# A change to a kernel

A Trainium2 kernel in Tile. Each change is traced through the code before it is run; then its result is given, and at the end why.

## The inputs

The reference program's inputs, by name, type and shape:

~~~text
x: float32 [4, 8, 512, 512]
L0_conv_Wq: float32 [512, 512]
L0_conv_bnq_g: float32 [512]
L0_conv_bnq_b: float32 [512]
L0_conv_bnq_m: float32 [512]
L0_conv_bnq_v: float32 [512]
L0_conv_Wk: float32 [512, 512]
L0_conv_bnk_g: float32 [512]
L0_conv_bnk_b: float32 [512]
L0_conv_bnk_m: float32 [512]
L0_conv_bnk_v: float32 [512]
L0_conv_Wv: float32 [512, 512]
L0_conv_bnv_g: float32 [512]
L0_conv_bnv_b: float32 [512]
L0_conv_bnv_m: float32 [512]
L0_conv_bnv_v: float32 [512]
L0_conv_Wp: float32 [512, 512]
L0_conv_bnp_g: float32 [512]
L0_conv_bnp_b: float32 [512]
L0_conv_bnp_m: float32 [512]
L0_conv_bnp_v: float32 [512]
L0_conv_bias_table: float32 [1023, 8]
L0_conv_gate_scale: float32 [512]
L0_conv_gate_shift: float32 [512]
L1_conv_w: float32 [8, 1, 13, 13]
L2_conv_weight: float32 [8, 8, 3, 3]
L2_conv_bias: float32 [8]
L3_conv_weight: float32 [8, 8, 3, 3]
L3_conv_bias: float32 [8]
~~~

## The kernel

This version passes the check below. Parts that the changes do not touch are left out, as marked.

~~~python
import math
from contextlib import ExitStack
import numpy as np
import concourse.bass as bass
import concourse.tile as tile
from concourse import bass_isa, mybir
from concourse._compat import with_exitstack
from concourse.masks import make_identity
F32 = mybir.dt.float32
BF16 = mybir.dt.bfloat16
F16 = mybir.dt.float16
F32R = mybir.dt.float32r
AF = mybir.ActivationFunctionType
ALU = mybir.AluOpType
AX = mybir.AxisListType
PSUM = bass.MemoryType.PSUM
P = 128
T, B, N, D, H = 4, 8, 512, 512, 8
DH = D // H
NC = N // P
G = 4
PAIR = B // G
EPS = 1e-5
MAX_Q = 127.0
ROUND = 12582912.0
K1, R1 = 13, 6
PH, NV = 4, D // 4
W1_IN, W1_OUT = 28, 16
W1_N = N // W1_OUT
X1_R, X1_U = N + 2 * R1, (D + 2 * R1) // PH
SHIFTS = 4
K1_P, M1 = W1_IN * PH, W1_OUT * PH
# ... lines 33 to 36 left out
BN = [f"L0_conv_bn{n}_{s}" for n in "qkvp" for s in "gbmv"]
COLS = BN + ["L0_conv_gate_scale", "L0_conv_gate_shift"]
# ... lines 39 to 46 left out
    same = (group[:, None] == group[None, :]).astype(np.float32)
# ... lines 48 to 54 left out
    c128 = np.concatenate(
        [block, same, ind, mask2.reshape(P, -1), eye.reshape(P, -1)], 1
    )
# ... lines 58 to 62 left out
def network(ctx: ExitStack, tc: tile.TileContext, i: dict, out: bass.AP):
    nc = tc.nc
    x_in = i["x"]
    x1d = [[tc.dram_tile([X1_R, PH * X1_U], F32, name=f"x1_{t}_{b}") for b in range(B)] for t in range(T)]
    x2d = [tc.dram_tile([B * N, D], F32, name=f"x2_{t}") for t in range(T)]
    const = ctx.enter_context(tc.tile_pool(name="const", bufs=1))
    small = ctx.enter_context(tc.tile_pool(name="small", bufs=2))
    n_c = i["c128"].shape[1] - SHIFTS * M1
    c128 = const.tile([P, n_c], F32, name="c128")
    nc.sync.dma_start(c128, i["c128"][:, :n_c])
    at = 0
    def part(n):
        nonlocal at
        at += n
        return c128[:, at - n : at]
    block, same, ind = part(P), part(P), part(G)
    mask2 = part(W2_N * 2)
    ident = const.tile([P, P], F32, name="ident")
    make_identity(nc, ident)
    n_half = PAIR * N * 2
    avg = const.tile([P, P], F32, name="avg")
    nc.vector.memset(avg, 1.0 / n_half)
    avg_quarter = const.tile([P, P], F32, name="avg_quarter")
    nc.vector.memset(avg_quarter, 0.5 / n_half)
    avg_same = const.tile([P, P], F32, name="avg_same")
    nc.vector.tensor_scalar_mul(avg_same, same, 1.0 / n_half)
    neg_half = const.tile([P, 4 * G], F32, name="neg_half")
    nc.vector.memset(neg_half, -0.5)
    def group_stats(stats, n_groups, n, mask, weights, psum, name, n_each=D // 2):
        mean, m2 = stats[:, :, :, 1], stats[:, :, :, 2]
        gs = [P, n_groups]
        buf = small.tile([P, n_groups, n], F32, tag="gbuf", name=f"gbuf_{name}")
        part_sum = small.tile(gs, F32, tag="gsum", name=f"gsum_{name}")
        m = small.tile(gs, F32, tag="gmean", name=f"gmean_{name}")
        r = small.tile(gs, F32, tag="grstd", name=f"grstd_{name}")
        masks = mask.unsqueeze(1).to_broadcast([P, n_groups, n]) if mask is not None else None
        def over_partitions(src):
            nc.vector.tensor_reduce(part_sum, src, AX.X, ALU.add)
            ps = psum.tile(gs, F32, tag="misc", name=f"gps_{name}")
            nc.tensor.matmul(ps, lhsT=weights, rhs=part_sum, start=True, stop=True)
            return ps
        if mask is None:
            nc.vector.tensor_copy(m, over_partitions(mean))
        else:
            nc.vector.tensor_mul(buf, mean, masks)
            nc.vector.tensor_copy(m, over_partitions(buf))
        nc.vector.tensor_sub(buf, mean, m.unsqueeze(2).to_broadcast([P, n_groups, n]))
        nc.vector.tensor_mul(buf, buf, buf)
        nc.vector.scalar_tensor_tensor(
            buf, m2, 1.0 / n_each, buf, op0=ALU.mult, op1=ALU.add
        )
        if mask is not None:
            nc.vector.tensor_mul(buf, buf, masks)
        nc.vector.tensor_scalar_add(r, over_partitions(buf), EPS)
        nc.gpsimd.tensor_tensor(r, r, neg_half[:, :n_groups], op=ALU.pow)
        return m, r
    st1 = [const.tile([P, T, PAIR, NC, 2, 6], F32, name=f"st1_{g}") for g in range(G)]
    band1d = tc.dram_tile([K1_P, B * SHIFTS * M1], F32, name="band1d")
    with ExitStack() as s:
        layer0(s, tc, i, x_in, x1d, ident, block, avg, group_stats, st1, band1d)
    late = ctx.enter_context(tc.tile_pool(name="late", bufs=1))
    st2 = late.tile([P, T, B, W1_N // 2 // N_PS1, 6], F32, name="st2")
    hi = late.tile([P, T, B], F32, name="hi")
    lo = late.tile([P, T, B], F32, name="lo")
# ... lines 127 to 132 left out
def layer0(s, tc, i, x_in, x1d, ident, block, avg, group_stats, st1, band1d):
    nc = tc.nc
    half_scale = 0.5 / math.sqrt(D)
    ps_mm = s.enter_context(tc.tile_pool(name="ps_mm", bufs=2, space=PSUM))
    ps_b = s.enter_context(tc.tile_pool(name="ps_b", bufs=2, space=PSUM))
    ps_1 = s.enter_context(tc.tile_pool(name="ps_1", bufs=1, space=PSUM))
    wpool = s.enter_context(tc.tile_pool(name="w0", bufs=1))
    wT = {}
    for n in "vkq":
        wT[n] = wpool.tile([P, NC, D], F32, name=f"w_{n}")
        nc.scalar.dma_start(wT[n], i[f"wT_{n}"].rearrange("(c p) e -> p c e", p=P))
    cols = wpool.tile([P, len(COLS), NC], F32, name="cols")
    nc.scalar.dma_start(cols.rearrange("p a b -> p (a b)"), i["cols"])
    wpT = [wpool.tile([P, NC, D], F32R, name=f"wp_{j}") for j in range(2)]
    toep = [wpool.tile([P, H, NC * P + N - P], BF16, name=f"toep_{j}") for j in range(3)]
    c_twice = {n: wpool.tile([P, D], F32, name=f"c2_{n}") for n in "vkp"}
    a_half = wpool.tile([P, 4, NC], F32, name="a_half")
    c_half = wpool.tile([P, 4, NC], F32, name="c_half")
    with ExitStack() as s1:
        bands1(s1, tc, i, band1d, ps_mm)
    with tc.tile_pool(name="prep", bufs=2) as prep:
        def split(dst, src, n):
            rest = prep.tile([P, n], F32, tag="rest", name="rest")
            nc.scalar.copy(dst[0], src)
            nc.vector.tensor_sub(rest, src, dst[0])
            nc.scalar.copy(dst[1], rest)
            nc.vector.tensor_sub(rest, rest, dst[1])
            nc.scalar.copy(dst[2], rest)
        bn = cols[:, :16, :].rearrange("p (n s) c -> p n s c", s=4)
        neg_half = prep.tile([P, 4, NC], F32, name="nh0", bufs=1)
        nc.vector.memset(neg_half, -0.5)
        nc.vector.tensor_scalar_add(a_half, bn[:, :, 3, :], EPS)
        nc.gpsimd.tensor_tensor(a_half, a_half, neg_half, op=ALU.pow)
        nc.vector.tensor_mul(a_half, a_half, bn[:, :, 0, :])
        wp32 = prep.tile([P, NC, D], F32, name="wp32", bufs=1)
        nc.scalar.dma_start(wp32, i["wT_p"].rearrange("(c p) e -> p c e", p=P))
        gate_scale, gate_shift = cols[:, 16, :], cols[:, 17, :]
        shift = ps_1.tile([P, NC], F32, tag="misc", name="shift")
        for e in range(NC):
            for k in range(NC):
                nc.tensor.matmul(
                    shift[:, e : e + 1],
                    lhsT=wp32[:, k, e * P : (e + 1) * P],
                    rhs=gate_shift[:, k : k + 1],
                    start=k == 0,
                    stop=k == NC - 1,
                )
        nc.vector.tensor_scalar_mul(c_half, bn[:, :, 2, :], -1.0)
        nc.vector.tensor_add(c_half[:, 3, :], c_half[:, 3, :], shift)
        nc.vector.tensor_mul(c_half, c_half, a_half)
        nc.vector.tensor_add(c_half, c_half, bn[:, :, 1, :])
        nc.vector.tensor_scalar_mul(c_half, c_half, 0.5)
        nc.vector.tensor_scalar_mul(a_half, a_half, 0.5)
        ones = prep.tile([P, P], F32, name="ones", bufs=1)
        nc.vector.memset(ones, 1.0)
        def along_free(cols):
            ps = ps_mm.tile([P, D], F32, tag="mm", name="ps_free")
            for c in range(NC):
                diag = prep.tile([P, P], F32, tag="diag", name="diag")
                nc.vector.tensor_scalar_mul(diag, ident, cols[:, c : c + 1])
                nc.tensor.matmul(
                    ps[:, c * P : (c + 1) * P], lhsT=ones, rhs=diag, start=True, stop=True
                )
            return ps
        def phases(x):
            return x.rearrange("p (v g) -> p g v", g=PH)
        for n in "vk":
            j = "qkvp".index(n)
            scale = along_free(a_half[:, j, :])
            for k in range(NC):
                nc.vector.tensor_mul(wT[n][:, k, :], wT[n][:, k, :], scale)
            nc.scalar.mul(c_twice[n], along_free(c_half[:, j, :]), 2.0)
        nc.scalar.mul(
            c_twice["p"].rearrange("p (g v) -> p g v", g=PH), phases(along_free(c_half[:, 3, :])), 2.0
        )
        scale = prep.tile([P, D], F32, name="scale_p", bufs=1)
        nc.scalar.copy(scale, along_free(a_half[:, 3, :]))
        for k in range(NC):
            wp = prep.tile([P, D], F32, tag="wp_k", name="wp_k")
            nc.vector.scalar_tensor_tensor(
                wp.rearrange("p (g v) -> p g v", g=PH), phases(wp32[:, k, :]),
                gate_scale[:, k : k + 1], phases(scale), op0=ALU.mult, op1=ALU.mult,
            )
            nc.scalar.copy(wpT[0][:, k, :], wp)
            nc.vector.tensor_sub(wp, wp, wpT[0][:, k, :].bitcast(F32))
            nc.scalar.copy(wpT[1][:, k, :], wp)
        n_u = toep[0].shape[2]
        table = i["table"]
        for h in range(H):
            hankel = prep.tile([P, n_u], F32, tag="hankel", name=f"hankel_{h}")
            nc.scalar.dma_start(
                hankel, bass.AP(table.tensor, h * (2 * N - 1), [[1, P], [1, n_u]])
            )
            split([w[:, h, :] for w in toep], hankel[:, ::-1], n_u)
    xp = s.enter_context(tc.tile_pool(name="x0", bufs=10))
    sp = s.enter_context(tc.tile_pool(name="s0", bufs=3))
    x1p = s.enter_context(tc.tile_pool(name="x1p", bufs=2))
    state = s.enter_context(tc.tile_pool(name="state", bufs=1))
    work = s.enter_context(tc.tile_pool(name="work", bufs=1))
    h_of = {n: state.tile([P, NC, N], F32, name=f"h_{n}") for n in "qkvop"}
    def load_stats(g, t, pair, stats):
        xt = x_in[t, g * PAIR + pair].rearrange("(c p) w -> p c w", p=P)
        for c in range(NC):
            xs = sp.tile([P, D], F32, tag="xs", name=f"xs_{g}_{t}_{pair}_{c}")
            nc.sync.dma_start(xs, xt[:, c, :])
            nc.vector.bn_stats(stats[:, t, pair, c, :], xs)
    def new_stats(g):
        return sp.tile([P, T, PAIR, NC, 6], F32, tag="st0", name=f"st0_{g}", bufs=2)
    def load_x(b, t):
        got = []
        for c in range(NC):
            xt = xp.tile([P, D], F32, tag="x", name=f"x_{b}_{t}_{c}")
            nc.sync.dma_start(xt, x_in[t, b, c * P : (c + 1) * P, :])
            got.append(xt)
        return got
    def fire(v, h, t, c_col, spikes):
        nc.vector.tensor_scalar(spikes, v, 1.0, None, op0=ALU.is_ge)
        if t < T - 1:
            nc.vector.scalar_tensor_tensor(v, v, 1.0, v, op0=ALU.is_lt, op1=ALU.mult)
            if c_col is None:
                nc.scalar.mul(h, v, 0.5)
            else:
                nc.scalar.activation(h, v, AF.Identity, bias=c_col, scale=0.5)
    def neuron_q(ps, c, t, spikes):
        a_col, c_col = a_half[:, 0, c : c + 1], c_half[:, 0, c : c + 1]
        h = h_of["q"][:, c, :]
        v = work.tile([P, N], F32, tag="v", name="v_q", bufs=3)
        if t == 0:
            nc.vector.tensor_scalar(v, ps, a_col, c_col, op0=ALU.mult, op1=ALU.add)
        else:
            nc.vector.scalar_tensor_tensor(v, ps, a_col, h, op0=ALU.mult, op1=ALU.add)
        fire(v, h, t, c_col, spikes)
    def potential(ps, n, c, t):
        before = c_twice[n] if t == 0 else h_of[n][:, c, :]
        v = work.tile([P, D], F32, tag="v", name=f"v_{n}", bufs=3)
        nc.vector.scalar_tensor_tensor(v, before, 0.5, ps, op0=ALU.mult, op1=ALU.add)
        return v
    def keep(v, n, c, t):
        if t < T - 1:
            h = h_of[n][:, c, :]
            nc.vector.scalar_tensor_tensor(h, v, 1.0, v, op0=ALU.is_lt, op1=ALU.mult)
            nc.gpsimd.tensor_add(h, h, c_twice[n])
    def transposed(xt, t, m, r):
        xn = []
        for k in range(NC):
            ps = ps_1.tile([P, N], F32, tag="xT", name="ps_xT", bufs=2)
            for c in range(NC):
                nc.tensor.transpose(
                    ps[:, c * P : (c + 1) * P], xt[c][:, k * P : (k + 1) * P], ident
                )
            xk = work.tile([P, N], F32, tag="xn", name="xn", bufs=4)
            nc.vector.tensor_scalar(
                xk, ps, m[:, t : t + 1], r[:, t : t + 1], op0=ALU.subtract, op1=ALU.mult
            )
            xn.append(xk)
        return xn
    def project_in(xn, t):
        got = {
            "q": work.tile([P, NC, N], F16, tag="q", name="q"),
            "k": work.tile([P, NC, D], BF16, tag="k", name="k"),
            "v": work.tile([P, NC, D], BF16, tag="vtok", name="vtok"),
        }
        for n in "vk":
            for c in range(NC):
                ps = ps_mm.tile([P, D], F32, tag="mm", name="ps_in")
                for k in range(NC):
                    nc.tensor.matmul(
                        ps, lhsT=xn[k][:, c * P : (c + 1) * P], rhs=wT[n][:, k, :],
                        start=k == 0, stop=k == NC - 1,
                    )
                v = potential(ps, n, c, t)
                nc.vector.tensor_scalar(got[n][:, c, :], v, 1.0, None, op0=ALU.is_ge)
                keep(v, n, c, t)
        for e in range(NC):
            ps = ps_mm.tile([P, N], F32, tag="mm", name="ps_in")
            for k in range(NC):
                nc.tensor.matmul(
                    ps, lhsT=wT["q"][:, k, e * P : (e + 1) * P], rhs=xn[k],
                    start=k == 0, stop=k == NC - 1,
                )
            neuron_q(ps, e, t, got["q"][:, e, :])
        return got
    def attend(got, t):
        q, k, v = got["q"], got["k"], got["v"]
        kv = ps_1.tile([P, NC, P], F32, tag="misc", name="ps_kv")
        for j in range(NC):
            cut = slice(j * P, (j + 1) * P)
            for c in range(NC):
                nc.tensor.matmul(
                    kv[:, j, :], lhsT=k[:, c, cut], rhs=v[:, c, cut],
                    start=c == 0, stop=c == NC - 1,
                )
        kvb = work.tile([P, NC, P], F16, tag="kvb", name="kvb")
        nc.vector.tensor_mul(kvb, kv, block.unsqueeze(1).to_broadcast([P, NC, P]))
        spikes = work.tile([P, NC, N], F32R, tag="so", name="so")
        for j in range(NC):
            pa = ps_1.tile([P, N], F32, tag="pa", name="ps_a")
            pb = ps_b.tile([P, N], F32, tag="pb", name="ps_b")
            nc.tensor.matmul(pa, lhsT=kvb[:, j, :], rhs=q[:, j, :], start=True, stop=True)
            for c in range(NC):
                u = P * (NC - 1 - c)
                for z in range(3):
                    for two in range(2):
                        h = 2 * j + two
                        nc.tensor.matmul(
                            pb[two * DH : (two + 1) * DH, :],
                            lhsT=v[:, c, h * DH : (h + 1) * DH],
                            rhs=toep[z][:, h, u : u + N],
                            start=c == 0 and z == 0,
                            stop=c == NC - 1 and z == 2,
                        )
            h = h_of["o"][:, j, :]
            w = work.tile([P, N], F32, tag="v", name="v_o", bufs=3)
            if t == 0:
                nc.scalar.mul(w, pa, half_scale)
            else:
                nc.vector.scalar_tensor_tensor(
                    w, pa, half_scale, h, op0=ALU.mult, op1=ALU.add
                )
            nc.vector.scalar_tensor_tensor(w, pb, 0.5, w, op0=ALU.mult, op1=ALU.add)
            fire(w, h, t, None, spikes[:, j, :])
        return spikes
    def project_out(so, xt, b, t):
        dst = x1d[t][b]
        last = D + 2 * R1 - 1
        for c in range(NC):
            ps = ps_mm.tile([P, D], F32, tag="mm", name="ps_out")
            for k in range(NC):
                for z in range(2):
                    nc.tensor.matmul(
                        ps, lhsT=so[:, k, c * P : (c + 1) * P], rhs=wpT[z][:, k, :],
                        start=k == 0 and z == 0, stop=k == NC - 1 and z == 1,
                    )
            v = potential(ps, "p", c, t)
            x1 = x1p.tile([P, PH, X1_U], F32, tag="x1", name=f"x1s_{b}_{t}_{c}")
            by_phase = xt[c].rearrange("p (v g) -> p g v", g=PH)
            for z in range(2):
                f, u = (2 * z + R1) % PH, (2 * z + R1) // PH
                own = x1[:, f : f + 2, u : u + NV]
                two = slice(2 * z, 2 * z + 2)
                nc.vector.scalar_tensor_tensor(
                    own, v.rearrange("p (g v) -> p g v", g=PH)[:, two, :], 1.0,
                    by_phase[:, two, :], op0=ALU.is_ge, op1=ALU.add,
                )
                nc.vector.bn_stats(st1[b // PAIR][:, t, b % PAIR, c, z, :], own)
            keep(v, "p", c, t)
            for f in range(PH):
                right = D + R1 + (f - R1 - D) % PH
                for first, end, mirror in ((f, R1, 2 * R1), (right, last + 1, 2 * (last - R1))):
                    n = len(range(first, end, PH))
                    u, fm, um = first // PH, (mirror - first) % PH, (mirror - first) // PH
                    nc.gpsimd.tensor_copy(
                        x1[:, f, u : u + n], x1[:, fm, um - n + 1 : um + 1][:, ::-1]
                    )
            flat = x1.rearrange("p f u -> p (f u)")
            at = R1 + c * P
            nc.gpsimd.dma_start(dst[at : at + P, :], flat)
            for n in range(R1):
                if c == 0:
                    nc.sync.dma_start(dst[n : n + 1, :], flat[R1 - n : R1 - n + 1, :])
                if c == NC - 1:
                    row = P - 1 - R1 + n
                    nc.sync.dma_start(dst[X1_R - 1 - n : X1_R - n, :], flat[row : row + 1, :])
    steps = [(b, t) for b in range(B) for t in range(T)]
    stats = new_stats(0)
    for t in range(T):
        for pair in range(PAIR):
            load_stats(0, t, pair, stats)
    xs = {0: load_x(*steps[0]), 1: load_x(*steps[1])}
    norm = group_stats(
        stats.rearrange("p t b c (h z) -> p t (b c h) z", z=3), T, PAIR * NC * 2, None, avg,
        ps_1, "x0",
    )
    got = project_in(transposed(xs[0], steps[0][1], *norm), steps[0][1])
    for n, (b, t) in enumerate(steps):
        g, in_group = divmod(n, PAIR * T)
        if g + 1 < G and in_group < PAIR * T - 1:
            if in_group == 0:
                stats = new_stats(g + 1)
                load_stats(g + 1, 0, 0, stats)
            load_stats(g + 1, *divmod(in_group + 1, PAIR), stats)
        if n + 2 < len(steps):
            xs[n + 2] = load_x(*steps[n + 2])
        if n + 1 < len(steps):
            if (n + 1) % (PAIR * T) == 0:
                norm = group_stats(
                    stats.rearrange("p t b c (h z) -> p t (b c h) z", z=3), T, PAIR * NC * 2,
                    None, avg, ps_1, f"x0_{g + 1}",
                )
            xn = transposed(xs[n + 1], steps[n + 1][1], *norm)
        so = attend(got, t)
        if n + 1 < len(steps):
            got = project_in(xn, steps[n + 1][1])
        project_out(so, xs.pop(n), b, t)
def bands1(s, tc, i, band1d, psum):
    nc = tc.nc
    pool = s.enter_context(tc.tile_pool(name="b1", bufs=1))
    c13 = pool.tile([K1, i["c13"].shape[1]], F32, name="c13")
    nc.scalar.dma_start(c13, i["c13"])
    w1 = pool.tile([K1, B, K1 + 2 * (PH - 1)], F32, name="w1")
    nc.vector.memset(w1, 0.0)
    taps = w1[:, :, PH - 1 : PH - 1 + K1]
    nc.scalar.dma_start(taps, i["w1"].rearrange("k (c d) -> k c d", c=B))
    band = pool.tile([K1_P, B, SHIFTS, M1], F32, name="band1")
    n_r = 4
    n_s = SHIFTS * PH
    c13 = c13.rearrange("k (f j) -> k f j", f=PH)
    for r0 in range(0, W1_OUT, n_r):
        ps = psum.tile([K1_P, n_r, B, n_s], F32, tag="mm", name="ps_band")
        for r in range(r0, r0 + n_r):
            at = (W1_OUT - 1 - r) * PH
            for f in range(PH):
                nc.tensor.matmul(
                    ps[:, r - r0, :, :].rearrange("p c z -> p (c z)"),
                    lhsT=c13[:, f, at : at + K1_P],
                    rhs=w1[:, :, f : f + n_s],
                    start=f == 0,
                    stop=f == PH - 1,
                )
        for z in range(SHIFTS):
            copy = nc.vector.tensor_copy if z % 2 else nc.scalar.copy
            copy(
                band[:, :, z, r0 * PH : (r0 + n_r) * PH].rearrange("p c (r o) -> p c r o", o=PH),
                ps[:, :, :, z * PH : (z + 1) * PH].rearrange("p r c o -> p c r o")[:, :, :, ::-1],
            )
    nc.scalar.dma_start(band1d, band.rearrange("p c s m -> p (c s m)"))
def layer1(s, tc, i, x1d, x2d, avg, group_stats, st1, st2, hi, lo, band1d):
    nc = tc.nc
    ps_c = s.enter_context(tc.tile_pool(name="ps_c", bufs=4, space=PSUM))
    ps_1 = s.enter_context(tc.tile_pool(name="ps_2", bufs=1, space=PSUM))
    xp = s.enter_context(tc.tile_pool(name="x1", bufs=3))
    op = s.enter_context(tc.tile_pool(name="o1", bufs=2))
    bp = s.enter_context(tc.tile_pool(name="bt1", bufs=2))
    row = PH * X1_U
    n_half = W1_N // 2
    wpool = s.enter_context(tc.tile_pool(name="w1", bufs=1))
    band = wpool.tile([K1_P, B, SHIFTS, M1], F32, name="band1")
    nc.scalar.dma_start(band.rearrange("p c s m -> p (c s m)"), band1d)
    eye = wpool.tile([K1_P, SHIFTS, M1], F32, name="eye")
# ... lines 472 to 475 left out
    taps = wpool.tile([K1, B, K1], F32, name="taps")
    nc.scalar.dma_start(taps, i["w1"].rearrange("k (c d) -> k c d", c=B))
    rows = wpool.tile([K1, B], F32, name="w1_rows")
    nc.vector.tensor_reduce(rows, taps, AX.X, ALU.add)
    ones = wpool.tile([K1, P], F32, name="ones")
    nc.vector.memset(ones, 1.0)
    ps = ps_1.tile([P, B], F32, tag="misc", name="ps_sum")
    nc.tensor.matmul(ps, lhsT=ones, rhs=rows, start=True, stop=True)
    w_sum = wpool.tile([P, B], F32, name="w_sum")
    nc.vector.tensor_copy(w_sum, ps)
    for g in range(G):
# ... lines 487 to 490 left out
        mr = bp.tile([P, T], F32, tag="mr", name=f"mr_{g}")
        nc.vector.tensor_mul(mr, m, r)
        for b in range(g * PAIR, (g + 1) * PAIR):
            off = bp.tile([P, T], F32, tag="off", name=f"off_{b}")
# ... lines 495 to 497 left out
            for t in range(T):
                src = x1d[t][b]
                xt = xp.tile([K1_P, W1_N, X1_U], F32, tag="x", name=f"x1_{b}_{t}")
# ... lines 501 to 509 left out
                bt = bp.tile([K1_P, SHIFTS, M1], F32, tag="bt", name=f"bt_{b}_{t}")
# ... lines 511 to 513 left out
                xo = op.tile([P, n_half // N_PS1, N_PS1 * NV], F32, tag="xo", name=f"xo1_{b}_{t}")
                for a in range(n_half // N_PS1):
                    ps = ps_c.tile([P, N_PS1 * NV], F32, tag="conv", name="ps_conv1")
# ... lines 517 to 546 left out
):
    nc = tc.nc
    ps_2 = s.enter_context(tc.tile_pool(name="ps_q", bufs=3, space=PSUM))
    ps_3 = s.enter_context(tc.tile_pool(name="ps_r", bufs=3, space=PSUM))
    ps_1 = s.enter_context(tc.tile_pool(name="ps_3", bufs=1, space=PSUM))
    wpool = s.enter_context(tc.tile_pool(name="w2", bufs=1))
    def col(name, n=1):
        return wpool.tile([P, n], F32, name=name)
    n_taps = 3 * B
    c24 = wpool.tile([n_taps, i["c24"].shape[1]], F32, name="c24")
    nc.scalar.dma_start(c24, i["c24"])
    w2 = wpool.tile([n_taps, n_taps], F32, name="w2t")
    nc.scalar.dma_start(w2, i["w2"])
    w3 = wpool.tile([n_taps, n_taps], F32, name="w3t")
# ... lines 561 to 564 left out
    def banded(w, dtype, name):
        band = wpool.tile([P, 3, P], dtype, name=name)
        ps = ps_1.tile([P, W2_ROWS, n_taps], F32, tag="misc", name=f"ps_{name}")
        for row in range(W2_ROWS):
# ... lines 569 to 578 left out
    wall = wpool.tile([P, n_taps * n_taps], F32, name="wall")
# ... lines 580 to 606 left out
    for name, src in (("m2", m), ("r2", r)):
        own = wpool.tile([P, T, G], F32, name=f"{name}_own")
# ... lines 609 to 618 left out
    x3p = s.enter_context(tc.tile_pool(name="x3", bufs=2))
    xp = s.enter_context(tc.tile_pool(name="x2", bufs=2))
    work = s.enter_context(tc.tile_pool(name="work2", bufs=2))
    n_at_once = 3
    groups = [range(k, min(k + n_at_once, W2_N - 1)) for k in range(0, W2_N - 1, n_at_once)]
    groups.append(range(W2_N - 1, W2_N))
    def conv(ps, band, x):
        for at, n, dx, g, v in (
            (0, PH, 1, 0, 1), (1, PH - 1, 0, 0, 1), (0, 1, 0, PH - 1, 0),
            (0, PH - 1, 2, 1, 1), (PH - 1, 1, 2, 0, 2),
        ):
            nc.tensor.matmul(
                ps[:, at * NV : (at + n) * NV], lhsT=band[:, dx, :],
                rhs=x[:, g : g + n, v : v + NV],
                start=dx == 1, stop=(dx, n) == (2, 1),
            )
    def edges(x, n):
        flat = x.rearrange("p n g v -> p n (g v)")
        first, last = (PH - 1) * (NV + 2), NV + 1
        nc.gpsimd.memset(flat[:, :n, last : first + 1 : first - last], 0.0)
    def layer2(t, x3, st3, ks):
        n = len(ks)
        xt = xp.tile([P, n_at_once, D], F32, tag="x", name=f"x2_{t}_{ks[0]}")[:, :n, :]
        src = x2d[t]
# ... lines 643 to 649 left out
        y = work.tile([P, n_at_once, D], F32, tag="y", name="y2", bufs=1)[:, :n, :]
# ... lines 651 to 655 left out
        xq = work.tile([P, n_at_once, PH, NV + 2], BF16, tag="xq", name="xq")
# ... lines 657 to 661 left out
        for j, k in enumerate(ks):
            ps = ps_2.tile([P, D], F32, tag="conv2", name="ps_conv2")
# ... lines 664 to 669 left out
    def halos(x3):
        last = W2_N - 1
        nc.sync.dma_start(x3[0:B, 1:last, :], x3[W2_STEP * B : (W2_STEP + 1) * B, 0 : last - 1, :])
        nc.sync.dma_start(x3[P - B : P, 0 : last - 1, :], x3[B : 2 * B, 1:last, :])
        row = W2_VALID[last][0]
        nc.sync.dma_start(x3[P - B : P, last - 1, :], x3[row * B : (row + 1) * B, last, :])
    def layer3(t, x3, m3, r3, k):
        xn = work.tile([P, 1, PH, NV + 2], F32, tag="xn3", name="xn3", bufs=3)
# ... lines 678 to 682 left out
        ps = ps_3.tile([P, D], F32, tag="conv3", name="ps_conv3")
        conv(ps, band3, xn[:, 0, :, :])
        o = work.tile([P, D], F32, tag="o3", name="o3", bufs=3)
# ... lines 686 to 690 left out
        row = W2_START[k]
# ... lines 692 to 694 left out
    before = None
    for t in range(T + 1):
        x3 = st3 = None
        if t < T:
            x3 = x3p.tile([P, W2_N, D], F32, tag="x3", name=f"x3_{t}")
            st3 = work.tile([P, W2_N, 6], F32, tag="st3", name=f"st3_{t}")
# ... lines 701 to 713 left out
        before = (x3, st3)
def kernel(**inputs):
# ... lines 716 to 718 left out
    c128, c13, c24 = shape_constants()
    taps = (2, 1, 3, 0)
    arrays = {
# ... lines 722 to 728 left out
        "b2": np.tile(a["L2_conv_bias"], W2_ROWS)[:, None],
        "b3": np.tile(a["L3_conv_bias"], W2_ROWS)[:, None],
# ... lines 731 to 736 left out
    aps = {
        k: nc.dram_tensor(f"in_{k}", v.shape, F32, kind="ExternalInput").ap()
        for k, v in arrays.items()
    }
    out = nc.dram_tensor("out_0", (T, B, N, D), F32, kind="ExternalOutput").ap()
    with tile.TileContext(nc) as tc:
        network(tc, aps, out)
    got = run_bass_kernel_spmd(nc, [{f"in_{k}": v for k, v in arrays.items()}], core_ids=[0])
    return got.results[0]["out_0"]
~~~

## The check

Each version is built for the chip and then run in the instruction-level simulator with its race detector on. The run must end, and the outputs must be finite and agree with the reference within bounds. A version can fail by a data race, a semaphore race, a deadlock, NaN or inf, wrong values, a read of memory that it has not written, or a refusal by the build. The simulator fills memory that was never written with NaN and refuses most reads of bytes that still belong to an earlier tile. Tile gives a tile its slot at its first write; tiles of one tag take their slots in the order in which the code first writes them, while other ready work may be reordered; a deadlock over slots is found when the kernel is built.

## Change 1, to the kernel above

~~~diff
--- before.py
+++ after.py
@@ -69,7 +69,7 @@
     small = ctx.enter_context(tc.tile_pool(name="small", bufs=2))
     n_c = i["c128"].shape[1] - SHIFTS * M1
     c128 = const.tile([P, n_c], F32, name="c128")
-    nc.sync.dma_start(c128, i["c128"][:, :n_c])
+    nc.gpsimd.dma_start(c128, i["c128"][:, :n_c])
     at = 0
     def part(n):
         nonlocal at
@@ -88,13 +88,13 @@
     nc.vector.tensor_scalar_mul(avg_same, same, 1.0 / n_half)
     neg_half = const.tile([P, 4 * G], F32, name="neg_half")
     nc.vector.memset(neg_half, -0.5)
-    def group_stats(stats, n_groups, n, mask, weights, psum, name, n_each=D // 2):
+    def group_stats(stats, n_groups, n, mask, weights, psum, name, n_each=D // 2, bufs=2):
         mean, m2 = stats[:, :, :, 1], stats[:, :, :, 2]
         gs = [P, n_groups]
         buf = small.tile([P, n_groups, n], F32, tag="gbuf", name=f"gbuf_{name}")
         part_sum = small.tile(gs, F32, tag="gsum", name=f"gsum_{name}")
-        m = small.tile(gs, F32, tag="gmean", name=f"gmean_{name}")
-        r = small.tile(gs, F32, tag="grstd", name=f"grstd_{name}")
+        m = small.tile(gs, F32, tag=f"gmean_{bufs}", name=f"gmean_{name}", bufs=bufs)
+        r = small.tile(gs, F32, tag=f"grstd_{bufs}", name=f"grstd_{name}", bufs=bufs)
         masks = mask.unsqueeze(1).to_broadcast([P, n_groups, n]) if mask is not None else None
         def over_partitions(src):
             nc.vector.tensor_reduce(part_sum, src, AX.X, ALU.add)
@@ -137,35 +137,76 @@
     ps_b = s.enter_context(tc.tile_pool(name="ps_b", bufs=2, space=PSUM))
     ps_1 = s.enter_context(tc.tile_pool(name="ps_1", bufs=1, space=PSUM))
     wpool = s.enter_context(tc.tile_pool(name="w0", bufs=1))
-    wT = {}
-    for n in "vkq":
-        wT[n] = wpool.tile([P, NC, D], F32, name=f"w_{n}")
-        nc.scalar.dma_start(wT[n], i[f"wT_{n}"].rearrange("(c p) e -> p c e", p=P))
+    wT = {n: wpool.tile([P, NC, D], F32, name=f"w_{n}") for n in "vkq"}
     cols = wpool.tile([P, len(COLS), NC], F32, name="cols")
-    nc.scalar.dma_start(cols.rearrange("p a b -> p (a b)"), i["cols"])
     wpT = [wpool.tile([P, NC, D], F32R, name=f"wp_{j}") for j in range(2)]
     toep = [wpool.tile([P, H, NC * P + N - P], BF16, name=f"toep_{j}") for j in range(3)]
     c_twice = {n: wpool.tile([P, D], F32, name=f"c2_{n}") for n in "vkp"}
     a_half = wpool.tile([P, 4, NC], F32, name="a_half")
     c_half = wpool.tile([P, 4, NC], F32, name="c_half")
-    with ExitStack() as s1:
-        bands1(s1, tc, i, band1d, ps_mm)
-    with tc.tile_pool(name="prep", bufs=2) as prep:
-        def split(dst, src, n):
-            rest = prep.tile([P, n], F32, tag="rest", name="rest")
-            nc.scalar.copy(dst[0], src)
-            nc.vector.tensor_sub(rest, src, dst[0])
-            nc.scalar.copy(dst[1], rest)
-            nc.vector.tensor_sub(rest, rest, dst[1])
-            nc.scalar.copy(dst[2], rest)
-        bn = cols[:, :16, :].rearrange("p (n s) c -> p n s c", s=4)
-        neg_half = prep.tile([P, 4, NC], F32, name="nh0", bufs=1)
+    xp = s.enter_context(tc.tile_pool(name="x0", bufs=10))
+    small0 = s.enter_context(tc.tile_pool(name="s0", bufs=4))
+    x1p = s.enter_context(tc.tile_pool(name="x1p", bufs=2))
+    state = s.enter_context(tc.tile_pool(name="state", bufs=1))
+    work = s.enter_context(tc.tile_pool(name="work", bufs=1))
+    def load_weights(n):
+        nc.scalar.dma_start(wT[n], i[f"wT_{n}"].rearrange("(c p) e -> p c e", p=P))
+    nc.scalar.dma_start(cols.rearrange("p a b -> p (a b)"), i["cols"])
+    bn = cols[:, :16, :].rearrange("p (n s) c -> p n s c", s=4)
+    ones = wpool.tile([P, P], F32, name="ones")
+    nc.vector.memset(ones, 1.0)
+    def batch_norms():
+        neg_half = wpool.tile([P, 4, NC], F32, name="nh0")
         nc.vector.memset(neg_half, -0.5)
         nc.vector.tensor_scalar_add(a_half, bn[:, :, 3, :], EPS)
         nc.gpsimd.tensor_tensor(a_half, a_half, neg_half, op=ALU.pow)
         nc.vector.tensor_mul(a_half, a_half, bn[:, :, 0, :])
-        wp32 = prep.tile([P, NC, D], F32, name="wp32", bufs=1)
+        nc.vector.tensor_scalar_mul(a_half, a_half, 0.5)
+        c = c_half[:, :3, :]
+        nc.vector.scalar_tensor_tensor(
+            c, bn[:, :3, 2, :], -1.0, a_half[:, :3, :], op0=ALU.mult, op1=ALU.mult
+        )
+        nc.vector.scalar_tensor_tensor(
+            c, bn[:, :3, 1, :], 0.5, c, op0=ALU.mult, op1=ALU.add
+        )
+    def along_free(cols):
+        ps = ps_mm.tile([P, D], F32, tag="mm", name="ps_free")
+        for c in range(NC):
+            diag = work.tile([P, P], F32, tag="diag", name="diag", bufs=2)
+            nc.vector.tensor_scalar_mul(diag, ident, cols[:, c : c + 1])
+            nc.tensor.matmul(
+                ps[:, c * P : (c + 1) * P], lhsT=ones, rhs=diag, start=True, stop=True
+            )
+        return ps
+    def phases(x):
+        return x.rearrange("p (v g) -> p g v", g=PH)
+    def prepare_in(n):
+        j = "qkvp".index(n)
+        scale = along_free(a_half[:, j, :])
+        for k in range(NC):
+            nc.vector.tensor_mul(wT[n][:, k, :], wT[n][:, k, :], scale)
+        nc.scalar.mul(c_twice[n], along_free(c_half[:, j, :]), 2.0)
+    def prepare_bias():
+        n_u = toep[0].shape[2]
+        table = i["table"]
+        hankel = state.tile([P, 2, n_u], F32, tag="h_o", name="hankel")
+        rest = state.tile([P, 2, n_u], F32, tag="h_p", name="rest")
+        for h in range(H):
+            src, r = hankel[:, h % 2, :], rest[:, h % 2, :]
+            nc.scalar.dma_start(
+                src, bass.AP(table.tensor, h * (2 * N - 1), [[1, P], [1, n_u]])
+            )
+            dst = [w[:, h, :] for w in toep]
+            nc.scalar.copy(dst[0], src[:, ::-1])
+            nc.vector.tensor_sub(r, src[:, ::-1], dst[0])
+            nc.scalar.copy(dst[1], r)
+            nc.vector.tensor_sub(r, r, dst[1])
+            nc.scalar.copy(dst[2], r)
+    def load_out():
+        wp32 = work.tile([P, NC, D], F32, tag="so", name="wp32")
         nc.scalar.dma_start(wp32, i["wT_p"].rearrange("(c p) e -> p c e", p=P))
+        return wp32
+    def prepare_out(wp32):
         gate_scale, gate_shift = cols[:, 16, :], cols[:, 17, :]
         shift = ps_1.tile([P, NC], F32, tag="misc", name="shift")
         for e in range(NC):
@@ -177,38 +218,17 @@
                     start=k == 0,
                     stop=k == NC - 1,
                 )
-        nc.vector.tensor_scalar_mul(c_half, bn[:, :, 2, :], -1.0)
-        nc.vector.tensor_add(c_half[:, 3, :], c_half[:, 3, :], shift)
-        nc.vector.tensor_mul(c_half, c_half, a_half)
-        nc.vector.tensor_add(c_half, c_half, bn[:, :, 1, :])
-        nc.vector.tensor_scalar_mul(c_half, c_half, 0.5)
-        nc.vector.tensor_scalar_mul(a_half, a_half, 0.5)
-        ones = prep.tile([P, P], F32, name="ones", bufs=1)
-        nc.vector.memset(ones, 1.0)
-        def along_free(cols):
-            ps = ps_mm.tile([P, D], F32, tag="mm", name="ps_free")
-            for c in range(NC):
-                diag = prep.tile([P, P], F32, tag="diag", name="diag")
-                nc.vector.tensor_scalar_mul(diag, ident, cols[:, c : c + 1])
-                nc.tensor.matmul(
-                    ps[:, c * P : (c + 1) * P], lhsT=ones, rhs=diag, start=True, stop=True
-                )
-            return ps
-        def phases(x):
-            return x.rearrange("p (v g) -> p g v", g=PH)
-        for n in "vk":
-            j = "qkvp".index(n)
-            scale = along_free(a_half[:, j, :])
-            for k in range(NC):
-                nc.vector.tensor_mul(wT[n][:, k, :], wT[n][:, k, :], scale)
-            nc.scalar.mul(c_twice[n], along_free(c_half[:, j, :]), 2.0)
+        c = c_half[:, 3, :]
+        nc.vector.tensor_sub(c, shift, bn[:, 3, 2, :])
+        nc.vector.tensor_mul(c, c, a_half[:, 3, :])
+        nc.vector.scalar_tensor_tensor(c, bn[:, 3, 1, :], 0.5, c, op0=ALU.mult, op1=ALU.add)
         nc.scalar.mul(
-            c_twice["p"].rearrange("p (g v) -> p g v", g=PH), phases(along_free(c_half[:, 3, :])), 2.0
-        )
-        scale = prep.tile([P, D], F32, name="scale_p", bufs=1)
+            c_twice["p"].rearrange("p (g v) -> p g v", g=PH), phases(along_free(c)), 2.0
+        )
+        scale = work.tile([P, D], F32, tag="v", name="scale_p", bufs=3)
         nc.scalar.copy(scale, along_free(a_half[:, 3, :]))
         for k in range(NC):
-            wp = prep.tile([P, D], F32, tag="wp_k", name="wp_k")
+            wp = work.tile([P, D], F32, tag="v", name="wp_k", bufs=3)
             nc.vector.scalar_tensor_tensor(
                 wp.rearrange("p (g v) -> p g v", g=PH), phases(wp32[:, k, :]),
                 gate_scale[:, k : k + 1], phases(scale), op0=ALU.mult, op1=ALU.mult,
@@ -216,35 +236,23 @@
             nc.scalar.copy(wpT[0][:, k, :], wp)
             nc.vector.tensor_sub(wp, wp, wpT[0][:, k, :].bitcast(F32))
             nc.scalar.copy(wpT[1][:, k, :], wp)
-        n_u = toep[0].shape[2]
-        table = i["table"]
-        for h in range(H):
-            hankel = prep.tile([P, n_u], F32, tag="hankel", name=f"hankel_{h}")
-            nc.scalar.dma_start(
-                hankel, bass.AP(table.tensor, h * (2 * N - 1), [[1, P], [1, n_u]])
-            )
-            split([w[:, h, :] for w in toep], hankel[:, ::-1], n_u)
-    xp = s.enter_context(tc.tile_pool(name="x0", bufs=10))
-    sp = s.enter_context(tc.tile_pool(name="s0", bufs=3))
-    x1p = s.enter_context(tc.tile_pool(name="x1p", bufs=2))
-    state = s.enter_context(tc.tile_pool(name="state", bufs=1))
-    work = s.enter_context(tc.tile_pool(name="work", bufs=1))
-    h_of = {n: state.tile([P, NC, N], F32, name=f"h_{n}") for n in "qkvop"}
-    def load_stats(g, t, pair, stats):
-        xt = x_in[t, g * PAIR + pair].rearrange("(c p) w -> p c w", p=P)
-        for c in range(NC):
-            xs = sp.tile([P, D], F32, tag="xs", name=f"xs_{g}_{t}_{pair}_{c}")
-            nc.sync.dma_start(xs, xt[:, c, :])
-            nc.vector.bn_stats(stats[:, t, pair, c, :], xs)
-    def new_stats(g):
-        return sp.tile([P, T, PAIR, NC, 6], F32, tag="st0", name=f"st0_{g}", bufs=2)
-    def load_x(b, t):
+    def load_x(b, t, name):
         got = []
         for c in range(NC):
-            xt = xp.tile([P, D], F32, tag="x", name=f"x_{b}_{t}_{c}")
+            xt = xp.tile([P, D], F32, tag="x", name=f"{name}_{b}_{t}_{c}")
             nc.sync.dma_start(xt, x_in[t, b, c * P : (c + 1) * P, :])
             got.append(xt)
         return got
+    def count(xt, stats, pair):
+        for c in range(NC):
+            nc.vector.bn_stats(stats[:, pair, c, :], xt[c])
+    def norm_of(g, t, stats):
+        return group_stats(
+            stats.rearrange("p b c (h z) -> p (b c h) z", z=3).unsqueeze(1), 1, PAIR * NC * 2,
+            None, avg, ps_1, f"x0_{g}_{t}", bufs=2 * T + 1,
+        )
+    def new_stats(g, t):
+        return small0.tile([P, PAIR, NC, 6], F32, tag="st0", name=f"st0_{g}_{t}")
     def fire(v, h, t, c_col, spikes):
         nc.vector.tensor_scalar(spikes, v, 1.0, None, op0=ALU.is_ge)
         if t < T - 1:
@@ -272,46 +280,33 @@
             h = h_of[n][:, c, :]
             nc.vector.scalar_tensor_tensor(h, v, 1.0, v, op0=ALU.is_lt, op1=ALU.mult)
             nc.gpsimd.tensor_add(h, h, c_twice[n])
-    def transposed(xt, t, m, r):
-        xn = []
-        for k in range(NC):
-            ps = ps_1.tile([P, N], F32, tag="xT", name="ps_xT", bufs=2)
-            for c in range(NC):
-                nc.tensor.transpose(
-                    ps[:, c * P : (c + 1) * P], xt[c][:, k * P : (k + 1) * P], ident
-                )
-            xk = work.tile([P, N], F32, tag="xn", name="xn", bufs=4)
-            nc.vector.tensor_scalar(
-                xk, ps, m[:, t : t + 1], r[:, t : t + 1], op0=ALU.subtract, op1=ALU.mult
-            )
-            xn.append(xk)
-        return xn
-    def project_in(xn, t):
-        got = {
+    def transposed(xt, k, m, r):
+        ps = ps_1.tile([P, N], F32, tag="xT", name="ps_xT", bufs=2)
+        for c in range(NC):
+            nc.tensor.transpose(
+                ps[:, c * P : (c + 1) * P], xt[c][:, k * P : (k + 1) * P], ident
+            )
+        xk = work.tile([P, N], F32, tag="xn", name="xn", bufs=6)
+        nc.vector.tensor_scalar(xk, ps, m, r, op0=ALU.subtract, op1=ALU.mult)
+        return xk
+    def new_spikes():
+        return {
             "q": work.tile([P, NC, N], F16, tag="q", name="q"),
             "k": work.tile([P, NC, D], BF16, tag="k", name="k"),
             "v": work.tile([P, NC, D], BF16, tag="vtok", name="vtok"),
         }
-        for n in "vk":
-            for c in range(NC):
-                ps = ps_mm.tile([P, D], F32, tag="mm", name="ps_in")
-                for k in range(NC):
-                    nc.tensor.matmul(
-                        ps, lhsT=xn[k][:, c * P : (c + 1) * P], rhs=wT[n][:, k, :],
-                        start=k == 0, stop=k == NC - 1,
-                    )
-                v = potential(ps, n, c, t)
-                nc.vector.tensor_scalar(got[n][:, c, :], v, 1.0, None, op0=ALU.is_ge)
-                keep(v, n, c, t)
-        for e in range(NC):
-            ps = ps_mm.tile([P, N], F32, tag="mm", name="ps_in")
-            for k in range(NC):
-                nc.tensor.matmul(
-                    ps, lhsT=wT["q"][:, k, e * P : (e + 1) * P], rhs=xn[k],
-                    start=k == 0, stop=k == NC - 1,
-                )
-            neuron_q(ps, e, t, got["q"][:, e, :])
-        return got
+    def project_in(n, c, xn, got, t):
+        ps = ps_mm.tile([P, D], F32, tag="mm", name="ps_in")
+        cut = slice(c * P, (c + 1) * P)
+        for k in range(NC):
+            lhsT, rhs = (wT["q"][:, k, cut], xn[k]) if n == "q" else (xn[k][:, cut], wT[n][:, k, :])
+            nc.tensor.matmul(ps, lhsT=lhsT, rhs=rhs, start=k == 0, stop=k == NC - 1)
+        if n == "q":
+            neuron_q(ps, c, t, got["q"][:, c, :])
+        else:
+            v = potential(ps, n, c, t)
+            nc.vector.tensor_scalar(got[n][:, c, :], v, 1.0, None, op0=ALU.is_ge)
+            keep(v, n, c, t)
     def attend(got, t):
         q, k, v = got["q"], got["k"], got["v"]
         kv = ps_1.tile([P, NC, P], F32, tag="misc", name="ps_kv")
@@ -328,7 +323,11 @@
         for j in range(NC):
             pa = ps_1.tile([P, N], F32, tag="pa", name="ps_a")
             pb = ps_b.tile([P, N], F32, tag="pb", name="ps_b")
-            nc.tensor.matmul(pa, lhsT=kvb[:, j, :], rhs=q[:, j, :], start=True, stop=True)
+            for two in range(2):
+                out = slice(two * DH, (two + 1) * DH)
+                nc.tensor.matmul(
+                    pa[out, :], lhsT=kvb[:, j, out], rhs=q[:, j, :], start=True, stop=True
+                )
             for c in range(NC):
                 u = P * (NC - 1 - c)
                 for z in range(3):
@@ -352,88 +351,127 @@
             nc.vector.scalar_tensor_tensor(w, pb, 0.5, w, op0=ALU.mult, op1=ALU.add)
             fire(w, h, t, None, spikes[:, j, :])
         return spikes
-    def project_out(so, xt, b, t):
+    def project_out(so, c, xt, b, t):
         dst = x1d[t][b]
         last = D + 2 * R1 - 1
-        for c in range(NC):
-            ps = ps_mm.tile([P, D], F32, tag="mm", name="ps_out")
-            for k in range(NC):
-                for z in range(2):
-                    nc.tensor.matmul(
-                        ps, lhsT=so[:, k, c * P : (c + 1) * P], rhs=wpT[z][:, k, :],
-                        start=k == 0 and z == 0, stop=k == NC - 1 and z == 1,
-                    )
-            v = potential(ps, "p", c, t)
-            x1 = x1p.tile([P, PH, X1_U], F32, tag="x1", name=f"x1s_{b}_{t}_{c}")
-            by_phase = xt[c].rearrange("p (v g) -> p g v", g=PH)
+        ps = ps_mm.tile([P, D], F32, tag="mm", name="ps_out")
+        for k in range(NC):
             for z in range(2):
-                f, u = (2 * z + R1) % PH, (2 * z + R1) // PH
-                own = x1[:, f : f + 2, u : u + NV]
-                two = slice(2 * z, 2 * z + 2)
-                nc.vector.scalar_tensor_tensor(
-                    own, v.rearrange("p (g v) -> p g v", g=PH)[:, two, :], 1.0,
-                    by_phase[:, two, :], op0=ALU.is_ge, op1=ALU.add,
-                )
-                nc.vector.bn_stats(st1[b // PAIR][:, t, b % PAIR, c, z, :], own)
-            keep(v, "p", c, t)
-            for f in range(PH):
-                right = D + R1 + (f - R1 - D) % PH
-                for first, end, mirror in ((f, R1, 2 * R1), (right, last + 1, 2 * (last - R1))):
-                    n = len(range(first, end, PH))
-                    u, fm, um = first // PH, (mirror - first) % PH, (mirror - first) // PH
-                    nc.gpsimd.tensor_copy(
-                        x1[:, f, u : u + n], x1[:, fm, um - n + 1 : um + 1][:, ::-1]
-                    )
-            flat = x1.rearrange("p f u -> p (f u)")
-            at = R1 + c * P
-            nc.gpsimd.dma_start(dst[at : at + P, :], flat)
-            for n in range(R1):
-                if c == 0:
-                    nc.sync.dma_start(dst[n : n + 1, :], flat[R1 - n : R1 - n + 1, :])
-                if c == NC - 1:
-                    row = P - 1 - R1 + n
-                    nc.sync.dma_start(dst[X1_R - 1 - n : X1_R - n, :], flat[row : row + 1, :])
+                nc.tensor.matmul(
+                    ps, lhsT=so[:, k, c * P : (c + 1) * P], rhs=wpT[z][:, k, :],
+                    start=k == 0 and z == 0, stop=k == NC - 1 and z == 1,
+                )
+        v = potential(ps, "p", c, t)
+        x1 = x1p.tile([P, PH, X1_U], F32, tag="x1", name=f"x1s_{b}_{t}_{c}")
+        by_phase = xt.rearrange("p (v g) -> p g v", g=PH)
+        for z in range(2):
+            f, u = (2 * z + R1) % PH, (2 * z + R1) // PH
+            own = x1[:, f : f + 2, u : u + NV]
+            two = slice(2 * z, 2 * z + 2)
+            nc.vector.scalar_tensor_tensor(
+                own, v.rearrange("p (g v) -> p g v", g=PH)[:, two, :], 1.0,
+                by_phase[:, two, :], op0=ALU.is_ge, op1=ALU.add,
+            )
+            nc.vector.bn_stats(st1[b // PAIR][:, t, b % PAIR, c, z, :], own)
+        keep(v, "p", c, t)
+        for f in range(PH):
+            right = D + R1 + (f - R1 - D) % PH
+            for first, end, mirror in ((f, R1, 2 * R1), (right, last + 1, 2 * (last - R1))):
+                n = len(range(first, end, PH))
+                u, fm, um = first // PH, (mirror - first) % PH, (mirror - first) // PH
+                nc.gpsimd.tensor_copy(
+                    x1[:, f, u : u + n], x1[:, fm, um - n + 1 : um + 1][:, ::-1]
+                )
+        flat = x1.rearrange("p f u -> p (f u)")
+        at = R1 + c * P
+        nc.gpsimd.dma_start(dst[at : at + P, :], flat)
+        for n in range(R1):
+            if c == 0:
+                nc.sync.dma_start(dst[n : n + 1, :], flat[R1 - n : R1 - n + 1, :])
+            if c == NC - 1:
+                row = P - 1 - R1 + n
+                nc.sync.dma_start(dst[X1_R - 1 - n : X1_R - n, :], flat[row : row + 1, :])
     steps = [(b, t) for b in range(B) for t in range(T)]
-    stats = new_stats(0)
-    for t in range(T):
-        for pair in range(PAIR):
-            load_stats(0, t, pair, stats)
-    xs = {0: load_x(*steps[0]), 1: load_x(*steps[1])}
-    norm = group_stats(
-        stats.rearrange("p t b c (h z) -> p t (b c h) z", z=3), T, PAIR * NC * 2, None, avg,
-        ps_1, "x0",
-    )
-    got = project_in(transposed(xs[0], steps[0][1], *norm), steps[0][1])
-    for n, (b, t) in enumerate(steps):
-        g, in_group = divmod(n, PAIR * T)
-        if g + 1 < G and in_group < PAIR * T - 1:
-            if in_group == 0:
-                stats = new_stats(g + 1)
-                load_stats(g + 1, 0, 0, stats)
-            load_stats(g + 1, *divmod(in_group + 1, PAIR), stats)
-        if n + 2 < len(steps):
-            xs[n + 2] = load_x(*steps[n + 2])
-        if n + 1 < len(steps):
-            if (n + 1) % (PAIR * T) == 0:
-                norm = group_stats(
-                    stats.rearrange("p t b c (h z) -> p t (b c h) z", z=3), T, PAIR * NC * 2,
-                    None, avg, ps_1, f"x0_{g + 1}",
-                )
-            xn = transposed(xs[n + 1], steps[n + 1][1], *norm)
-        so = attend(got, t)
-        if n + 1 < len(steps):
-            got = project_in(xn, steps[n + 1][1])
-        project_out(so, xs.pop(n), b, t)
-def bands1(s, tc, i, band1d, psum):
+    last = len(steps) - 1
+    norms, xs, xns = {}, {}, {}
+    def statistics(g, t, pair, xt):
+        key = g, t
+        if pair == 0:
+            norms[key] = new_stats(g, t)
+        count(xt, norms[key], pair)
+        if pair == PAIR - 1:
+            norms[key] = norm_of(g, t, norms[key])
+    def transpose(n, k):
+        if n <= last:
+            b, t = steps[n]
+            xns.setdefault(n, []).append(transposed(xs[n], k, *norms[b // PAIR, t]))
+            if k == NC - 1:
+                del xs[n]
+    def load(n):
+        if n <= last:
+            xs[n] = load_x(*steps[n], "x")
+    load(0)
+    bands1(tc, i, band1d, ps_mm, work, state)
+    load_weights("v")
+    statistics(0, 0, 0, xs[0])
+    statistics(0, 0, 1, load_x(1, 0, "xs"))
+    batch_norms()
+    load_weights("k")
+    load_weights("q")
+    wp32 = load_out()
+    for k in range(NC):
+        transpose(0, k)
+    prepare_in("v")
+    prepare_in("k")
+    load(1)
+    statistics(0, 1, 0, xs[1])
+    statistics(0, 1, 1, load_x(1, 1, "xs"))
+    h_of = {n: state.tile([P, NC, N], F32, tag=f"h_{n}", name=f"h_{n}") for n in "vkq"}
+    for n in range(-1, last + 1):
+        b, t = steps[max(n, 0)]
+        if n >= 0:
+            so = attend(spikes, t)
+            residual = load_x(b, t, "xr")
+        if n + 1 <= last:
+            spikes = new_spikes()
+            g, j = divmod(n + 1, PAIR * T)
+            load(n + 2)
+            if g == 0 and 2 <= n + 2 < T:
+                statistics(0, n + 2, 0, xs[n + 2])
+                statistics(0, n + 2, 1, load_x(1, n + 2, "xs"))
+            if g + 1 < G:
+                t_next, pair = divmod(j, PAIR)
+                statistics(
+                    g + 1, t_next, pair, load_x((g + 1) * PAIR + pair, t_next, "xs")
+                )
+        for a, name in enumerate("vkq"):
+            for c in range(NC):
+                if n + 1 <= last:
+                    project_in(name, c, xns[n + 1], spikes, steps[n + 1][1])
+                if n >= 0 and a < 2 and c % 2:
+                    project_out(so, 2 * a + c // 2, residual[2 * a + c // 2], b, t)
+                if a == 2 and c % 2:
+                    transpose(n + 2, c // 2)
+        if n + 1 <= last:
+            del xns[n + 1]
+        for k in range(2, NC):
+            transpose(n + 2, k)
+        if n < 0:
+            prepare_bias()
+            prepare_out(wp32)
+            for name in "op":
+                h_of[name] = state.tile([P, NC, N], F32, tag=f"h_{name}", name=f"h_{name}")
+def bands1(tc, i, band1d, psum, work, state):
     nc = tc.nc
-    pool = s.enter_context(tc.tile_pool(name="b1", bufs=1))
-    c13 = pool.tile([K1, i["c13"].shape[1]], F32, name="c13")
+    n_w, n_c = K1 + 2 * (PH - 1), i["c13"].shape[1]
+    both = work.tile([K1, n_c + B * n_w], F32, tag="q", name="c13")
+    c13 = both[:, :n_c]
     nc.scalar.dma_start(c13, i["c13"])
-    w1 = pool.tile([K1, B, K1 + 2 * (PH - 1)], F32, name="w1")
+    w1 = both[:, n_c:].rearrange("k (c d) -> k c d", c=B)
     nc.vector.memset(w1, 0.0)
     taps = w1[:, :, PH - 1 : PH - 1 + K1]
     nc.scalar.dma_start(taps, i["w1"].rearrange("k (c d) -> k c d", c=B))
-    band = pool.tile([K1_P, B, SHIFTS, M1], F32, name="band1")
+    band = state.tile([K1_P, B, SHIFTS, M1], F32, tag="h_q", name="band1")
     n_r = 4
     n_s = SHIFTS * PH
     c13 = c13.rearrange("k (f j) -> k f j", f=PH)
~~~

### Trace

1. Hunks in order.
 - The c128 load moves from the sync queue to gpsimd.
 - `group_stats` gains `bufs`; its m and r tags become `gmean_{bufs}` and `grstd_{bufs}`.
 - The layer0 pools open early. The `prep` and `b1` pools vanish, and their tiles move to tags "diag", "h_o", "h_p", "so", "v", "q", "h_q" and to wpool.
 - The batch-norm algebra is rewritten.
 - Statistics become one group per (g, t), with st0 `bufs=4` and m/r 9 slots.
 - Tag "xn" goes from 4 to 6 slots, and x tiles are reloaded as residual.
 - The `pa` matmul splits into two 64-column halves.
 - `project_in`, `project_out` and `transposed` are cut into single chunks, interleaved by a loop from n=-1.

2. c128: `nc.gpsimd.dma_start(c128, ...)` has equal dtypes on both sides and is a plain copy, legal on that queue. Its readers (`same`, `block`) are tracked through the tile. Closed.

3. Borrowed slot sizes per partition.
 - "q": c13 width is at least 4·(60+112)=688 floats, plus 8·19=152, so 840·4=3360 bytes; q is 4·512·2=4096.
 - "h_q": band1 is 8·4·64·4=8192; h_q is 4·512·4=8192.
 - "h_o" and "h_p": n_u = 512+512-128 = 896, and 2·896·4=7168 fits in 8192.
 - "so": wp32 is 8192, as is so. "v": scale_p and wp_k are 2048, as before.
 - Removed: xs 3·2048, and st0 falls from 1536 to 768. Added: two xn (4096), diag 1024, ones 512, nh0 64 and about 18·32 for m/r. Layer0's main phase does not grow. The later layers carry only the few hundred bytes of m/r in `small`; their total cannot be formed because parts are left out.

4. Single-slot tags: does any second tile wait on a reader that comes after it?
 - "q": c13's last reader is the last band matmul, before the first `neuron_q`.
 - "h_q": the scalar DMA to band1d reads band before h_q is written at n=-1.
 - "so": wp32 is written by `load_out()` and last read in `prepare_out`, at the end of n=-1; so is first written in `attend` at n=0.
 - "h_o"/"h_p": hankel and rest are finished in `prepare_bias`; the new h tiles are first written at n=0.
 - The halves `h % 2` reuse bytes inside one live tile, so head 2's DMA overwrites what head 0's instructions read. That overlap is in the tile's access history, and Tile places the wait.

5. Tag "v", 3 slots, in `prepare_out`: scale_p stays live through all four k. wp_k(0) and wp_k(1) take the other two slots. Does wp_k(2) need scale's slot? Under fixed rotation it would, and scale is read by that very instruction. Slots come from a free pool, however, and wp_k(0) is released after `nc.scalar.copy(wpT[1][:, 0, :], wp)`, so wp_k(2) takes that one. No cycle.

6. Tag "xn", 6 slots. At n=-1, `xns[0]` holds 4. In the q pass c=1 calls `transpose(1, 0)` and c=3 calls `transpose(1, 1)`, making 6. The last reader of `xns[0]` is `project_in("q", 3, ...)`, issued just before the second of these. k=2 and 3 come after it and take released slots. Middle and last trips match, and at n=30 and 31 `n <= last` stops further transposes.

7. Tag "x", 10 slots.
 - Start: load(0) 4 and the (1,0) statistics 4, making 8. load(1) takes 2 and then slots released by `bn_stats` or by the transposes of step 0.
 - n=-1 runs `load(n + 2)` = load(1) a second time. The first copy is then read only by `count`, already issued, so it frees. The data is identical.
 - n=0: residual 4 and xs[2] 4 are held. Statistics loads stream through 2 slots: chunk 2 needs chunk 0's `bn_stats`, which needs only chunk 0's DMA. xs[1] was fully transposed at n=-1. The second statistics load streams likewise.
 - Residuals free in `project_out`, after all these loads; nothing among the loads depends on it. Middle trips hold 8+2. Last trip n=31: residual only.

8. Is each norm made before use? `norms[0,0]` and `norms[0,1]` precede the loop. At n=0, `n + 2`=2 makes (0,2) before `transpose(2, k)`; n=1 makes (0,3). Step 4 at n=2 uses (0,0) again. For group 1, j=0..7 gives `divmod(j, 2)`, so (1,0) completes at n=0 and (1,3) at n=6; step 8 is transposed at n=6 with (1,0). At most 4 old and 4 new m/r are live, against 9 slots. st0: partial (1,0) and partial (0,2) coexist, two of four.

9. Statistics shapes: a [P,2,4,6] tile becomes [P,16,3], and unsqueeze gives [P,1,16,3]. `avg` is 1/n_half with n_half = 2·512·2 = 2048 = 128·16, so the mean weight is right. `neg_half[:, :1]` matches [P,1], and m, r serve as [P,1] fp32 scalars sharing one dtype.

10. Algebra. Old: 0.5·((−mean+shift)·a+beta). New q, k, v: −mean·(a/2)+0.5·beta. New p: (shift−mean)·(a/2)+0.5·beta. These are equal apart from rounding. `c_half[:, 3, :]` is first written by the `tensor_sub`, which has a single PSUM input, as the Trainium skill's PSUM page requires of VectorE. `a_half` is halved before `along_free` reads it, as before.

11. PSUM. Banks: mm 2, pb 2, xT 2, pa 1, misc 1, total 8. The split writes `pa[0:64]` and `pa[64:128]`, each with `start=True`. Does the second clear or overwrite the first? The PSUM page puts the cleared region at the bank times the quadrants written: 0–1, then 2–3. They are disjoint, and neither half accumulates later. Contraction still covers all 128 partitions, so the value is unchanged. Both operands stay F16. In `prepare_in`, scale and the second `along_free` result fit in two mm slots.

12. Interleaving. `attend(spikes, t)` is written before `new_spikes()`, so the single-slot q, k, vtok are released by attend's matmuls. a=0,1 with c=1,3 gives output chunks 0,1,2,3, each once, with `residual` of the same chunk. so is released before the next attend. h_p is per chunk, its read before its rewrite. `h_of["o"]` and `["p"]` exist before n=0, and t=0 reads neither. toep, wpT and `c_twice["p"]` are written at the end of n=-1. wT v and k are scaled before the loop; q is unscaled, as `a_col` is applied later.

13. Left-out lines in network, layer1 and the later layers decide nothing visible here; their `group_stats` calls fall to the default of two slots.

14. Weighing: no fault was found on any printed line. The riskiest new access is the reuse of borrowed slots, above all scale_p beside four wp_k on the three-slot tag "v", closed by `nc.scalar.copy(wpT[1][:, k, :], wp)` releasing each wp into the free pool. Next is the 10-slot "x" tag at n=0, closed by `nc.vector.bn_stats(stats[:, pair, c, :], xt[c])`. The remaining risk is a slot deadlock or lack of space. The forecast is that the version will pass.

Verdict before the run: it passes the check (chance of passing: 86 in 100).

### Result

The version passed the check.

## Why change 1 passed

A near version deadlocked:

~~~text
DeadlockException: Deadlock detected!
Tile gmean_x0_0_2_928 (needed by I-933, InstTensorCopy from kernel.py::105) is waiting for a slot of tag 'gmean' of pool 'small' (bufs=2); all of that tag's slots are held by gmean_x0_0_0_281, gmean_x0_0_1_424.
Tile x_0_3_2_1409 (needed by I-1410, InstDMACopy from kernel.py::243) is waiting for a slot of tag 'x' of pool 'x0' (bufs=10); all of that tag's slots are held by x_0_2_0_901, x_0_2_1_903, x_0_2_2_905, x_0_2_3_907, x_0_3_0_1405, x_0_3_1_1407, xr_0_1_0_1394, xr_0_1_1_1396, xr_0_1_2_1398, xr_0_1_3_1400.
[cut]
~~~

From that version to this one:

~~~diff
--- before.py
+++ after.py
@@ -89,11 +89,11 @@
     neg_half = const.tile([P, 4 * G], F32, name="neg_half")
     nc.vector.memset(neg_half, -0.5)
-    def group_stats(stats, n_groups, n, mask, weights, psum, name, n_each=D // 2):
+    def group_stats(stats, n_groups, n, mask, weights, psum, name, n_each=D // 2, bufs=2):
         mean, m2 = stats[:, :, :, 1], stats[:, :, :, 2]
         gs = [P, n_groups]
         buf = small.tile([P, n_groups, n], F32, tag="gbuf", name=f"gbuf_{name}")
         part_sum = small.tile(gs, F32, tag="gsum", name=f"gsum_{name}")
-        m = small.tile(gs, F32, tag="gmean", name=f"gmean_{name}")
-        r = small.tile(gs, F32, tag="grstd", name=f"grstd_{name}")
+        m = small.tile(gs, F32, tag=f"gmean_{bufs}", name=f"gmean_{name}", bufs=bufs)
+        r = small.tile(gs, F32, tag=f"grstd_{bufs}", name=f"grstd_{name}", bufs=bufs)
         masks = mask.unsqueeze(1).to_broadcast([P, n_groups, n]) if mask is not None else None
         def over_partitions(src):
@@ -250,5 +250,5 @@
         return group_stats(
             stats.rearrange("p b c (h z) -> p (b c h) z", z=3).unsqueeze(1), 1, PAIR * NC * 2,
-            None, avg, ps_1, f"x0_{g}_{t}",
+            None, avg, ps_1, f"x0_{g}_{t}", bufs=2 * T + 1,
         )
     def new_stats(g, t):
~~~

The easiest place to break is the lifetime of the per-step norms. `statistics` makes one m and one r for each `(g, t)`, and `transpose` reads `norms[b // PAIR, t]` for both batches of the group. The pair for (0,0) serves step 0 and then step 4, which is transposed at n=2. The pair for (0,1) serves steps 1 and 5. Yet (0,2) must be written at n=0, because step 2 is transposed in that trip.

With `bufs=2`, the near version's message shows `gmean_x0_0_0_281` and `gmean_x0_0_1_424` holding both slots while `gmean_x0_0_2_928` waits. Releasing the first needs step 4, which lies behind step 2. The printed wait on tag `x` likely follows from this: `x_0_2_0_901` to `x_0_2_3_907` cannot be transposed without that norm, and with `x_0_3` and the `xr_0_1` residuals they fill all ten slots.

`bufs=2 * T + 1` gives nine slots of each. The peak is six, for instance (0,0) to (0,3) with (1,0) and (1,1) at n=2. The rule comes from the message and the stated slot order: when all of a tag's slots are held, its next tile waits until a held slot's last reader is done. The passing kernel before the change kept one `[P, T]` norm per group, so two slots were enough.

On a chip. No chip run of this version is shown, and a pass in the simulator leaves that open.

The trace in hindsight. The forecast was right. Step 8 decided it: it follows (0,0) to step 4 at n=2, places (0,2) at n=0, and sets "At most 4 old and 4 new m/r" against nine slots. That bound holds; the exact peak is six. Step 14 ranked tag "v" and tag "x" as the riskiest and left out m/r, the place where the near version stopped. Step 13 rests on left-out lines for the later `group_stats` calls. The pass settles the doubts in step 14 about slots and space, and the wp_k order on tag "v" in step 5.

To carry over. When one result covering all time steps is split into one tile per step that a later batch reads again, count the tiles live between first write and last reader, and compare with that tag's `bufs`, including groups computed ahead.
